# A change to a kernel

A Trainium2 kernel in raw Bass. Each change is traced through the code before it is run; then its result is given, and at the end why.

## The inputs

The reference program's inputs, by name, type and shape:

~~~text
x: float32 [3125, 256]
src: int32 [50000]
dst: int32 [50000]
L0_gnn_W: float32 [256, 256]
L0_gnn_b: float32 [256]
L1_gnn_Wq: float32 [256, 256]
L1_gnn_bq: float32 [256]
L1_gnn_Wk: float32 [256, 256]
L1_gnn_bk: float32 [256]
L1_gnn_Wv: float32 [256, 256]
L1_gnn_bv: float32 [256]
L1_gnn_Wskip: float32 [256, 256]
L1_gnn_bskip: float32 [256]
L1_gnn_Wgate: float32 [1, 768]
L1_gnn_bgate: float32 [1]
L1_gnn_ln_w: float32 [256]
L1_gnn_ln_b: float32 [256]
L1_gnn_prelu_a: float32 []
L2_gnn_weight: float32 [256, 256]
L2_gnn_attn_l: float32 [4, 64]
L2_gnn_attn_r: float32 [4, 64]
L3_gnn_W1: float32 [256, 256]
L3_gnn_b1: float32 [256]
L3_gnn_W2: float32 [256, 256]
L3_gnn_b2: float32 [256]
~~~

## The kernel

This version passes the check below. Parts that the changes do not touch are left out, as marked.

~~~python
from contextlib import ExitStack
import concourse.bass as bass
from concourse import mybir
F32 = mybir.dt.float32
BF16 = mybir.dt.bfloat16
I32 = mybir.dt.int32
ALU = mybir.AluOpType
ACT = mybir.ActivationFunctionType
X_AXIS = mybir.AxisListType.X
P = 128
N = 3125
E = 50000
D = 256
H = 4
HD = D // H
NT = 26
USED = -(-N // P)
TAIL = N - (USED - 1) * P
ROWS = 392
# ... lines 20 to 23 left out
WG = 104
GRP = 8
RING = 2 * GRP
ITER = NW // RING
AW = D + 2 * H
BIG = 1.0e30
EPS = 1e-5
NPAIR = NT // 2
TABLES = 4
SW = D + 1
def ds(at, count):
    return slice(at, at + count) if isinstance(at, int) else bass.ds(at, count)
def pipeline(engine, steps):
    lead, lag = max(a for a, _ in steps), min(a for a, _ in steps)
    def peeled(rounds):
        for i in rounds:
            for ahead, step in steps:
                if 0 <= i + ahead < NPAIR:
                    step(i + ahead)
    peeled(range(-lead, -lag))
    with engine.Fori(0, NPAIR - lead + lag) as i:
        for ahead, step in steps:
            step(i + (ahead - lag))
    peeled(range(NPAIR - lead, NPAIR - lag))
def gnn_kernel(nc, x, edges, edges_t, w_all, w_l2, bias, attn, wgate, scalars, out):
    ctx = ExitStack()
    with ctx:
        def sb(name, shape, dt=F32):
            return ctx.enter_context(nc.sbuf_tensor(name, shape, dt))
        def sem(name):
            return ctx.enter_context(nc.semaphore(name))
# ... lines 55 to 59 left out
        l2_table = table("l2_table", AW)
# ... lines 61 to 64 left out
        feat = sb("feat", [P, NT, D])
        acc = [sb(f"acc{n}", [P, NT, AW]) for n in range(2)]
        aux = sb("aux", [P, NT, D])
# ... lines 68 to 71 left out
        w_sb = sb("w_sb", [P, 2, 7 * D])
        w2_sb = sb("w2_sb", [P, 2, AW])
        bias_bc = sb("bias_bc", [P, 9 * D])
        wgate_bc = sb("wgate_bc", [P, 3 * D])
        scal_bc = sb("scal_bc", [P, 2])
        stage = sb("stage", [P, 2, D])
# ... lines 78 to 113 left out
        score = sb("score", [P, NW, H])
        stats = sb("stats", [P, NT, 6])
        mv = sb("mv", [P, NT, 2])
        sd = sb("sd", [P, NT])
        rstd = sb("rstd", [P, NT])
# ... lines 119 to 124 stand in the diff
        alpha = sb("alpha", [P, NT, H])
        den4 = sb("den4", [P, NT, H])
        eps_col = sb("eps_col", [P, 1])
# ... lines 128 to 132 left out
        def within(tensor, at, shape, dt=F32):
# ... lines 134 to 143 left out
        NB = NW // 32
# ... lines 145 to 189 left out
        prod = within(pairs, 0, [P, 2, 2 * D])
# ... lines 191 to 196 left out
        ps = ctx.enter_context(nc.psum_tensor("ps", [P, 8, 512], F32))
# ... lines 198 to 201 left out
        l2_stored, rows_stored = sem("l2_stored"), sem("rows_stored")
# ... lines 203 to 209 left out
        rowsf_ready, rowsT_ready, meta_ready = sem("rowsf_ready"), sem("rowsT_ready"), sem("meta_ready")
        deg_ready, deg_rooted = sem("deg_ready"), sem("deg_rooted")
        var_ready, rooted, feat_ready = sem("var_ready"), sem("rooted"), sem("feat_ready")
# ... lines 213 to 219 stand in the diff
        tris_ready, ranks_full, ranks_out = sem("tris_ready"), sem("ranks_full"), sem("ranks_out")
        row_loaded, row_seen, hots_ready = sem("row_loaded"), sem("row_seen"), sem("hots_ready")
        looked_up, rank_ready, edge_put = sem("looked_up"), sem("rank_ready"), sem("edge_put")
# ... lines 223 to 227 left out
        dve_seq = sem("dve_seq")
        pool_steps = sem("pool_steps")
        idx_staged = sem("idx_staged")
        staged = sem("staged")
        turned = sem("turned")
        xT_ready = sem("xT_ready")
        projected = sem("projected")
# ... lines 235 to 240 stand in the diff
        mask_ready = [sem(f"mask_ready{n}") for n in range(4)]
        summed = {n: sem(f"summed{n}") for n in (AGG0, ATT)}
        added = {n: sem(f"added{n}") for n in (AGG0, ATT)}
# ... lines 244 to 252 left out
        XW, Q, K, V, SKIP, L2P, L3P = range(7)
# ... lines 254 to 257 left out
        def one(t, tile):
            return t[:, ds(tile, 1), 0:D].rearrange("p a b -> p (a b)")
        def two(t, p, width=D):
            return t[:, ds(p * 2, 2), 0:width]
# ... lines 262 to 265 left out
        def _(sp):
# ... lines 267 to 277 left out
            sp.dma_start(w_sb[:], w_all.rearrange("(k p) n -> p k n", p=P)).then_inc(in_w, 16)
            sp.dma_start(w2_sb[:, :, 0:D], w_l2.rearrange("(k p) n -> p k n", p=P)).then_inc(in_w, 16)
            sp.dma_start(bias_bc[:], bias.partition_broadcast(P)).then_inc(in_w, 16)
            sp.dma_start(attn_bc.rearrange("p a b -> p (a b)"), attn.partition_broadcast(P)).then_inc(in_w, 16)
            sp.dma_start(wgate_bc[:], wgate.partition_broadcast(P)).then_inc(in_w, 16)
            sp.dma_start(scal_bc[:], scalars.partition_broadcast(P)).then_inc(in_w, 16)
            def store(table_ap, src, done):
                sp.dma_start(table_ap.rearrange("(t p) f -> p t f", p=P), src).then_inc(done, 16)
            sp.wait_ge(zeros_ready, 1)
            for t in sums:
                sp.dma_start(t.rearrange("(t p) f -> p t f", p=P),
                             zeros.unsqueeze(1).to_broadcast([P, NT + 1, SW])).then_inc(cleared, 16)
# ... lines 290 to 292 left out
            with sp.If_ne(unsorted, 0):
# ... lines 294 to 296 left out
                with sp.Fori(0, FULL_ROWS) as j:
                    sp.wait_ge(row_seen, j)
                    load_row(bass.ds(j, 1))
# ... lines 300 to 304 left out
            store(y0_table, aux[:], y0_stored)
            with sp.Fori(0, NPAIR) as p:
                sp.wait_ge(evacuated, p * 2 + (Q * NT + 4))
                sp.dma_start(q_table.rearrange("(t p) f -> p t f", p=P)[:, bass.ds(p * 2, 2), :],
                             acc[0][:, bass.ds(p * 2, 2), 0:D]).then_inc(q_stored, 16)
            with sp.Fori(0, NT) as t:
# ... lines 311 to 318 stand in the diff
                sp.dma_start(src_row[:, half, :, :].rearrange("p w e -> p (w e)"),
                             src_rows[start_row, :].rearrange("w e -> (w e)").partition_broadcast(P)
# ... lines 321 to 325 left out
            with sp.Fori(0, ITER - 1) as i:
                for half in range(2):
                    sp.wait_ge(same_ready, i * 2 + (half + 1))
                    load_sources(bass.ds(i * RING + (2 + half) * GRP, GRP), half)
# ... lines 330 to 340 left out
            sp.wait_ge(out_ready, 1)
            sp.dma_start(out[0:HALF * P, :].rearrange("(t p) f -> p t f", p=P),
                         feat[:, 0:HALF, :]).then_inc(out_stored, 16)
            sp.wait_ge(out_ready, 2)
            sp.dma_start(out[HALF * P:(USED - 1) * P, :].rearrange("(t p) f -> p t f", p=P),
                         feat[:, HALF:USED - 1, :]).then_inc(out_stored, 16)
            sp.dma_start(out[(USED - 1) * P:N, :], feat[0:TAIL, USED - 1, :]).then_inc(out_stored, 16)
            sp.wait_ge(out_stored, 48)
        @block.gpsimd
        def _(pool):
# ... lines 351 to 394 left out
            def gathers(loop, table_ap, free, per_group, later):
                before = GATHERS.index(loop) * NGRP
                with pool.Fori(0, ITER) as i:
                    for half in range(2):
                        pool.wait_ge(free, i * (2 * per_group) + (half * per_group + later))
                        pool.sem_inc(pool_steps, 1)
                        pool.tensor_copy(idx_stage[:, half, :],
                                         srcT[:, bass.ds(i * RING + half * GRP, GRP)]).then_inc(idx_staged, 1)
                        pool.wait_ge(idx_staged, i * 2 + (before + half + 1))
                        pool.sem_inc(pool_steps, 1)
                        for j in range(GRP):
                            slot = half * GRP + j
                            pool.indirect_dma_start(
                                out=ring[:, slot, 0:D], out_offset=None, in_=table_ap,
                                in_offset=bass.IndirectOffsetOnAxis(ap=idx_stage[:, half, j:j + 1], axis=0),
# ... lines 410 to 412 left out
            pool.sem_inc(kept, 2)
            with pool.Fori(0, NPAIR) as p:
                for a in range(2):
                    pool.wait_ge(staged, p * 2 + (Q * NT + a + 1))
                    pool.tensor_copy(feat[:, bass.ds(p * 2 + a, 1), :].rearrange("p a b -> p (a b)"),
                                     stage[:, a, :]).then_inc(kept, 1)
            pool.wait_ge(q_stored, 16 * NPAIR)
            gathers(SCORE, q_table, scored, 4, 0)
# ... lines 421 to 427 stand in the diff
                                        ).then_inc(l2_got, 16)
                pool.indirect_dma_start(out=ral[:, t, :], out_offset=None, in_=al_table,
                                        in_offset=bass.IndirectOffsetOnAxis(ap=l2_idx[:, 0, t:t + 1], axis=0),
                                        ).then_inc(l2_got, 16)
            pool.wait_ge(y3_ready, 1)
# ... lines 433 to 435 left out
            with pool.Fori(0, ITER) as i:
                for half in range(2):
                    pool.wait_ge(idx_ready, i * 2 + (half + 1))
                    pool.sem_inc(pool_steps, 1)
                    for j in range(GRP):
# ... lines 441 to 443 left out
                        pool.sem_inc(pool_steps, 1)
                        pool.wait_ge(summed_in[n], i * (16 * RING // TABLES) + 16 * (slot // TABLES))
                        pool.sem_inc(pool_steps, 1)
# ... lines 447 to 450 left out
                        if j == TABLES - 1:
                            pool.sem_inc(group_in, 1)
        @block.scalar
        def _(act):
            act.wait_ge(const_ready, 9)
            def turn_nodes(proj, features):
                base = proj * NT
                if features:
                    act.wait_ge(feat_ready, features)
                else:
                    act.wait_ge(kept, 2 + NT)
                with act.Fori(0, NPAIR) as i:
                    for a in range(2):
                        nc.scalar.copy(stage[:, a, :], feat[:, bass.ds(i * 2 + a, 1), :]
                                       .rearrange("p a b -> p (a b)")).then_inc(staged, 1)
                    for a in range(2):
                        act.wait_ge(turned, i * 2 + (base + a + 1))
                        act.wait_ge(projected, i * 2 + (base + a + 1))
                        nc.scalar.copy(xT[:, a, :, :].rearrange("p k n -> p (k n)"),
                                       ps[:, a, 0:2 * P]).then_inc(xT_ready, 1)
            def blocks_out(first, dst):
                for g in range(NB):
                    act.wait_ge(block_turned, first + g + 1)
                    src = ps[:, (first + g) % 2, 0:P]
                    if len(dst(g).shape) == 3:
                        src = src.rearrange("p (w h) -> p w h", h=H)
                    nc.scalar.copy(dst(g), src).then_inc(block_out, 1)
            def root(n):
                act.wait_ge(var_ready, n)
                nc.scalar.activation(sd[:], mv[:, :, 1], ACT.Sqrt, bias=eps_col[:, 0:1]).then_inc(rooted, 1)
            act.sem_inc(evacuated, 2)
            act.wait_ge(in_x, 32)
            with act.Fori(0, NPAIR) as i:
                for a in range(2):
                    nc.scalar.copy(stage[:, a, :], feat[:, bass.ds(i * 2 + a, 1), :]
                                   .rearrange("p a b -> p (a b)")).then_inc(staged, 1)
                for a in range(2):
                    act.wait_ge(turned, i * 2 + (a + 1))
                    act.wait_ge(projected, i * 2 + (a + 1))
                    nc.scalar.copy(xT[:, a, :, :].rearrange("p k n -> p (k n)"),
                                   ps[:, a, 0:2 * P]).then_inc(xT_ready, 1)
                for a in range(2):
                    act.wait_ge(projected, i * 2 + (a + 3))
                    nc.scalar.copy(aux[:, bass.ds(i * 2 + a, 1), :].rearrange("p a b -> p (a b)"),
                                   ps[:, 2 + a, 0:D]).then_inc(evacuated, 1)
            act.wait_ge(deg_ready, 1)
            nc.scalar.activation(dsq[:], deg[:], ACT.Sqrt, bias=ones[:, 0:1]).then_inc(deg_rooted, 1)
            act.wait_ge(dinv_ready, 1)
            act.wait_ge(evacuated, 2 + NT)
            for t in range(HALF, NT):
                nc.scalar.mul(aux[:, t, :], aux[:, t, :], dinv[:, t:t + 1]).then_inc(y0_ready, 1)
            blocks_out(0, lambda g: turnedT[:, g, :])
            def deviation(u, src):
                def step(p):
                    act.wait_ge(mean_made, p + (u * NPAIR + 1))
                    act.wait_ge(sd_made, p + u * NPAIR)
                    for a in range(2):
                        ins = nc.scalar.activation(squares[:, a, :], one(src, p * 2 + a), ACT.Square,
                                                   bias=less_mean[:, ds(p * 2 + a, 1)],
                                                   accum_out=square_sums[:, a:a + 1])
                    ins.then_inc(squared, 1)
                    act.wait_ge(squared, p + (u * NPAIR + 1))
# ... lines 513 to 524 stand in the diff
                return step
            def turned_out(proj):
                def step(p):
                    for a in range(2):
                        act.wait_ge(turned, p * 2 + (proj * NT + a + 1))
                        act.wait_ge(projected, p * 2 + (proj * NT + a + 1))
# ... lines 531 to 538 stand in the diff
                for side in range(2):
                    for half in range(2):
                        act.wait_ge(maskT_full[SCORE], i * 4 + (side * 2 + half + 1))
# ... lines 542 to 544 left out
                    if side == 0:
                        nc.scalar.copy(stage[:, 0, :], one(feat, i)).then_inc(staged, 1)
                    else:
# ... lines 548 to 550 left out
                        act.wait_ge(projected, i + (V * NT + 3))
                        nc.scalar.copy(one(acc[1], i), ps[:, 7, 0:D]).then_inc(evacuated, 1)
# ... lines 553 to 555 left out
            nc.scalar.activation(turnedT, turnedT, ACT.Exp, scale=HD ** -0.5).then_inc(exps_ready, 1)
            blocks_out(2 * NB, lambda g: score[:, g * 32:g * 32 + 32, :])
            with act.Fori(0, NT) as t:
                nc.scalar.copy(stage[:, 0, :], one(feat, t)).then_inc(staged, 1)
                act.wait_ge(turned, t + (SKIP * NT + 1))
                nc.scalar.copy(xT[:, 0, :, :].rearrange("p k n -> p (k n)"),
# ... lines 562 to 577 stand in the diff
                for side in range(2):
                    for half in range(2):
                        act.wait_ge(maskT_full[SPREAD], i * 4 + (side * 2 + half + 1))
                        act.wait_ge(row_full, i * RING + side * GRP)
                        nc.scalar.copy(maskT[:, half * 4:half * 4 + 4, :].rearrange("p a b -> p (a b)"),
                                       ps[:, half, :]).then_inc(maskT_ready[SPREAD], 1)
                    act.wait_ge(group_in, i * 2 + side)
# ... lines 585 to 592 stand in the diff
            pe.wait_ge(ones_ready, 1)
            pe.sem_inc(projected, 2)
            def project(proj, w, c0, n):
                base = proj * NT
                with pe.Fori(0, NPAIR) as i:
                    for a in range(2):
                        pe.wait_ge(staged, i * 2 + (base + a + 1))
                        pe.transpose(ps[:, a, 0:P], stage[:, a, 0:P], ident[:])
                        pe.transpose(ps[:, a, P:2 * P], stage[:, a, P:2 * P], ident[:]).then_inc(turned, 1)
                    for a in range(2):
                        pe.wait_ge(xT_ready, i * 2 + (base + a + 1))
                        pe.wait_ge(evacuated, i * 2 + (base + a + 1))
                        pe.matmul(ps[:, 2 + a, 0:n], xT[:, a, 0, :], w[:, 0, c0:c0 + n], start=True, stop=False)
                        pe.matmul(ps[:, 2 + a, 0:n], xT[:, a, 1, :], w[:, 1, c0:c0 + n],
                                  start=False, stop=True).then_inc(projected, 1)
            def turn_blocks(first, src):
                for g in range(NB):
                    if first + g >= 2:
                        pe.wait_ge(block_out, first + g - 1)
                    pe.transpose(ps[:, (first + g) % 2, 0:P], src(g), ident[:]).then_inc(block_turned, 1)
# ... lines 613 to 618 left out
            def aggregate(loop, banks, width, beside=None):
                before = GATHERS.index(loop) * ITER * 16
                pe.sem_inc(summed[loop], RING)
# ... lines 622 to 702 left out
            pe.wait_ge(evacuated, 2 + NT)
# ... lines 704 to 710 left out
            def turn(proj):
                def step(p):
                    for a in range(2):
                        pe.wait_ge(staged, p * 2 + (proj * NT + a + 1))
                        pe.wait_ge(xT_ready, p * 2 + (proj * NT + a - 1))
                        pe.transpose(ps[:, a, 0:P], stage[:, a, 0:P], ident[:])
                        pe.transpose(ps[:, a, P:2 * P], stage[:, a, P:2 * P], ident[:]).then_inc(turned, 1)
                return step
            def product(proj, w, c0, n):
                def step(p):
                    for a in range(2):
                        pe.wait_ge(xT_ready, p * 2 + (proj * NT + a + 1))
                        pe.wait_ge(evacuated, p * 2 + (proj * NT + a + 1))
                        pe.matmul(ps[:, 2 + a, 0:n], xT[:, a, 0, :], w[:, 0, c0:c0 + n], start=True, stop=False)
# ... lines 725 to 731 stand in the diff
                    pe.wait_ge(staged, t + (proj * NT + 1))
                    pe.wait_ge(xT_ready, t + proj * NT)
                    pe.transpose(ps[:, bank, 0:P], stage[:, 0, 0:P], ident[:])
                    pe.transpose(ps[:, bank, P:2 * P], stage[:, 0, P:2 * P], ident[:]).then_inc(turned, 1)
                else:
                    pe.wait_ge(xT_ready, t + (proj * NT + 1))
                    pe.wait_ge(evacuated, t + (proj * NT + 2))
                    to = ps[:, bank + 1, 0:D]
                    pe.matmul(to, xT[:, 0, 0, :], w_sb[:, 0, c0:c0 + D], start=True, stop=False)
                    pe.matmul(to, xT[:, 0, 1, :], w_sb[:, 1, c0:c0 + D], start=False, stop=False)
                    pe.matmul(to, ones[0:1, :], bias_bc[0:1, its_bias * D:(its_bias + 1) * D], start=False,
                              stop=True).then_inc(projected, 1)
            pe.wait_ge(evacuated, 2 + (K + 1) * NT)
            pe.sem_inc(k_ready, 4)
            tile_regs = [pe.alloc_register(f"k_tile{j}") for j in range(GRP)]
            with pe.Fori(0, ITER) as i:
                for half in range(2):
# ... lines 749 to 751 left out
                    for j in range(GRP):
                        if j % 2 == 0:
                            pe.wait_ge(scored, i * 8 + (half * 4 + j // 2 + 1))
                        mm = pe.matmul(ps[:, 2 + j // 2, (j % 2) * D:(j % 2 + 1) * D], maskT[:, j, :],
                                       aux[:, bass.ds(tiles[j], 1), :].rearrange("p a b -> p (a b)"),
# ... lines 757 to 765 left out
            turn_blocks(2 * NB, lambda g: turnedT[:, g, :])
            def skip(t, step):
                if step % 4 == 0:
# ... lines 769 to 775 stand in the diff
                for half in range(2):
                    pe.load(tile_regs, tile_i[0:1, bass.ds(i * RING + half * GRP, GRP)])
                    tiles = [pe.snap(r, min_val=0, max_val=NT - 1) for r in tile_regs]
# ... lines 779 to 797 left out
        def _(v):
            chain = [0]
            def link(ins):
                chain[0] += 1
                ins.then_inc(dve_seq, 1)
                v.wait_ge(dve_seq, chain[0])
            def bias(n, count=1):
                return bias_bc[:, n * D:(n + count) * D]
            def over_tiles(row, tiles=NT):
                return row.unsqueeze(1).to_broadcast([P, tiles, row.shape[-1]])
# ... lines 808 to 825 left out
            with v.Fori(0, NPAIR) as i:
                for group in range(4):
                    v.wait_ge(counted, i * 4 + (group + 1))
                    for j in range(GRP):
                        ins = v.tensor_scalar(at_place[:, group, j, :], iota_b,
# ... lines 831 to 848 left out
            with v.If_ne(unsorted, 0):
# ... lines 850 to 860 left out
                def rank_row(j, at, n, loaded, before):
# ... lines 862 to 874 left out
                    then(v.scalar_tensor_tensor(out=rank_of[0:n, :], in0=ps[0:n, 4, 0:NT], scalar=1.0,
                                                in1=tile_hot[0:n, :], op0=ALU.mult, op1=ALU.mult,
                                                accum_out=rank_f[0:n, 1:2]), j)
# ... lines 878 to 913 left out
            for g in range(4):
                ins = v.tensor_scalar(tile_diag[:, g, :], ident[0:WG, 0:WG], tcol[:, g:g + 1], None, ALU.mult)
# ... lines 916 to 928 left out
            def evacuate(proj, write):
                base = proj * NT
                with v.Fori(0, NPAIR) as i:
                    for a in range(2):
                        v.wait_ge(projected, i * 2 + (base + a + 3))
                        write(a, lambda t: t[:, bass.ds(i * 2 + a, 1), :].rearrange("p a b -> p (a b)")
                              ).then_inc(evacuated, 1)
                v.wait_ge(evacuated, 2 + base + NT)
# ... lines 937 to 958 left out
            def per_node(col, width=D):
                return col.unsqueeze(2).to_broadcast([P, NT, width])
# ... lines 961 to 977 left out
            def spread_ends(rows, n):
                for side, e in enumerate((0, P - 1)):
                    ins = v.tensor_tensor(ends[:, side, :, :], lane[:].unsqueeze(1).to_broadcast([P, NB, 32]),
# ... lines 981 to 1011 left out
            def layernorm(src, dst, tiles=NT):
                norms[0] += 1
                for t in range(tiles):
                    ins = v.bn_stats(stats[:, t, :], src[:, t, :])
                link(ins)
                for t in range(tiles):
                    ins = v.bn_aggr(mv[:, t, :], stats[:, t, :])
                link(ins)
                v.sem_inc(var_ready, 1)
                v.wait_ge(rooted, norms[0])
                link(v.reciprocal(rstd[:], sd[:]))
                for t in range(tiles):
                    ins = v.tensor_scalar(dst[:, t, :], src[:, t, :], mv[:, t, 0:1], rstd[:, t:t + 1],
                                          ALU.subtract, ALU.mult)
                link(ins)
            a0, a1 = acc[0][:, :, 0:D], acc[1][:, :, 0:D]
            v.wait_ge(y0_stored, 16)
            aggregate(AGG0)
            def merge(p):
                v.tensor_tensor(two(acc[0], p), two(acc[0], p), two(acc[1], p), ALU.add).then_inc(merged, 1)
            def negated_mean(u):
                def step(p):
                    v.wait_ge(summed_up, p + (u * NPAIR + 1))
                    v.tensor_scalar(less_mean[:, ds(p * 2, 2)], feature_sums[:], -1.0 / D, None,
                                    ALU.mult).then_inc(mean_made, 1)
                return step
            def scale(u):
                def step(p):
                    v.wait_ge(sd_made, p + (u * NPAIR + 1))
                    v.reciprocal(rstd[:, ds(p * 2, 2)], sd[:, ds(p * 2, 2)]).then_inc(rstd_made, 1)
                    v.wait_ge(rstd_made, p + (u * NPAIR + 1))
                    v.scalar_tensor_tensor(out=shift[:, ds(p * 2, 2)], in0=less_mean[:, ds(p * 2, 2)], scalar=1.0,
                                           in1=rstd[:, ds(p * 2, 2)], op0=ALU.mult,
                                           op1=ALU.mult).then_inc(scale_made, 1)
                return step
            def residual(p):
                v.wait_ge(relued, p + 1)
                for a in range(2):
                    t = p * 2 + a
                    ins = v.scalar_tensor_tensor(out=one(acc[0], t), in0=one(acc[0], t), scalar=1.0,
                                                 in1=one(feat, t), op0=ALU.mult, op1=ALU.add,
                                                 accum_out=feature_sums[:, a:a + 1])
                ins.then_inc(summed_up, 1)
            def relu_scaled(p):
                v.wait_ge(merged, p + 1)
                for a in range(2):
                    ins = v.tensor_scalar(one(acc[0], p * 2 + a), one(acc[0], p * 2 + a),
                                          dinv[:, ds(p * 2 + a, 1)], 0.0, ALU.mult, ALU.max)
                ins.then_inc(relued, 1)
            def q_out(p):
                for a in range(2):
# ... lines 1063 to 1069 stand in the diff
                for q in range(4):
                    slot = half * GRP + 2 * q
                    for n in range(2):
# ... lines 1073 to 1076 left out
                    v.tensor_tensor(prod[:, q % 2, :].rearrange("p (a b) -> p a b", a=2),
                                    ps[:, 2 + q, :].rearrange("p (a b) -> p a b", a=2),
                                    ring[:, slot:slot + 2, 0:D],
                                    ALU.mult).then_inc(prod_ready, 1)
# ... lines 1081 to 1084 left out
            v.sem_inc(scored, 4)
# ... lines 1086 to 1105 left out
            for side in range(2):
                ins = v.tensor_tensor(placed[:, side, :, :], lane[:].unsqueeze(1).to_broadcast([P, NB, 32]),
                                      carry[:, side, :].rearrange("p (b n) -> p b n", n=32), ALU.mult)
            link(ins)
            link(v.tensor_reduce(carry_in.rearrange("p s b -> p (s b)"),
                                 placed.rearrange("p s b n -> p (s b) n"), X_AXIS, ALU.add))
            for side, e in enumerate((0, P - 1)):
                ins = v.tensor_tensor(runT[:, :, e], runT[:, :, e], carry_in[:, side, :], ALU.max)
            link(ins)
            row_maxima(runT)
            link(v.tensor_tensor(turnedT, turnedT, runT, ALU.subtract))
            v.sem_inc(less_m, 1)
# ... lines 1118 to 1123 stand in the diff
                    v.wait_ge(got[half * GRP + n], i * 16 + (2 * ITER * 16 + 16))
                    if n == 0:
                        v.tensor_copy(ring[:, half * GRP:(half + 1) * GRP, D:D + H],
                                      score[:, bass.ds(at, GRP), :])
                    if n % 2 == 1:
                        slot = half * GRP + n - 1
                        rows = ring[:, slot:slot + 2, 0:D].rearrange("p w (h d) -> p w h d", d=HD)
                        v.tensor_tensor(rows, rows,
# ... lines 1132 to 1172 stand in the diff
            link(v.tensor_tensor(ral[:], ral[:], acc[1][:, :, D:D + H], ALU.add))
            link(v.tensor_scalar(alpha[:], ral[:], 0.0, 0.01, ALU.min, ALU.mult))
            link(v.scalar_tensor_tensor(out=ral[:], in0=ral[:], scalar=0.0, in1=alpha[:], op0=ALU.max, op1=ALU.add))
            link(v.tensor_reduce(small[:, 3, :], ral[:], X_AXIS, ALU.max))
            link(v.tensor_tensor(ral[:], ral[:], per_node(small[:, 3, :], H), ALU.subtract))
            v.sem_inc(l2_logits, 1)
            v.wait_ge(l2_exps, 1)
            link(v.tensor_reduce(small[:, 3, :], alpha[:], X_AXIS, ALU.add))
            link(v.reciprocal(small[:, 3, :], small[:, 3, :]))
            link(v.tensor_tensor(alpha[:], alpha[:], per_node(small[:, 3, :], H), ALU.mult))
            for h in range(H):
                ins = v.tensor_tensor(a1[:, :, h * HD:(h + 1) * HD], a1[:, :, h * HD:(h + 1) * HD],
                                      per_node(alpha[:, :, h], HD), ALU.mult)
            link(ins)
            link(v.tensor_reduce(tmp64, a1.rearrange("p t (h d) -> p t d h", d=HD), X_AXIS, ALU.add))
            for h in range(H):
                ins = v.tensor_tensor(aux[:, :, h * HD:(h + 1) * HD], feat[:, :, h * HD:(h + 1) * HD],
                                      tmp64, ALU.add)
            link(ins)
# ... lines 1192 to 1198 stand in the diff
                return v.tensor_tensor(at(aux), ps[:, 2 + a, D:2 * D], bias(7), ALU.add)
            evacuate(L3P, l3_out)
            link(v.memset(acc[0][:, :, D:SW], 1.0))
            link(v.memset(srcf[:, NW:], 0.0))
            link(v.tensor_copy(srcf[:, 0:NW], srcT[:]))
            v.sem_inc(y3_ready, 1)
            v.sem_inc(srcf_ready, 1)
            v.wait_ge(tri_ready, 1)
            shape3 = [P, GRP, P]
            def make_same(side, at):
                v.tensor_tensor(same, src_row[:, side, :, :], srcf[:, at].unsqueeze(2).to_broadcast(shape3),
# ... lines 1210 to 1213 left out
            v.tensor_tensor(earlier, same, before_tri.unsqueeze(1).to_broadcast(shape3),
                            ALU.mult).then_inc(same_ready, 1)
            def spread(i, half):
# ... lines 1217 to 1219 left out
                at = bass.ds(i * RING + half * GRP, GRP)
# ... lines 1221 to 1223 left out
                v.scalar_tensor_tensor(out=to_spare2, in0=ps[:, 6, 0:GRP], scalar=0.5, in1=to_spare,
                                       op0=ALU.is_gt, op1=ALU.mult).then_inc(idx_steps, 1)
                v.wait_ge(same_made, i * 2 + (half + 2))
                v.tensor_tensor(earlier, same, before_tri.unsqueeze(1).to_broadcast(shape3),
                                ALU.mult).then_inc(same_ready, 1)
                v.wait_ge(idx_steps, i * 4 + (half * 2 + 2))
                v.wait_ge(group_in, i * 2 + half)
                v.tensor_tensor(idx_stage[:, half, :], srcf[:, at], to_spare2, ALU.add).then_inc(idx_ready, 1)
# ... lines 1232 to 1248 left out
def kernel(**inputs):
# ... lines 1250 to 1253 left out
    rows = np.zeros((ROWS * P, 2), np.int32)
# ... lines 1255 to 1261 left out
    bias = np.concatenate([f[n] for n in ("L0_gnn_b", "L1_gnn_bq", "L1_gnn_bv", "L1_gnn_bk", "L1_gnn_bskip",
# ... lines 1263 to 1277 left out
~~~

## The check

Each version is built for the chip and then run in the instruction-level simulator with its race detector on. The run must end, and the outputs must be finite and agree with the reference within bounds. A version can fail by a data race, a semaphore race, a deadlock, NaN or inf, wrong values, a read of memory that it has not written, or a refusal by the build. The simulator fills memory that was never written with NaN and refuses most reads of bytes that still belong to an earlier tile. The race detector takes semaphore waits and drains, with what follows from them, as order. Queue order serves between TensorE's matmuls and transposes, except in the row-tile case below; on another engine it does not order a compute instruction's write after an earlier compute instruction's read, whatever the distance. It also counts as data races, when nothing orders them, two engines on one PSUM bank and 32-partition quadrant, reads included; two matmuls from different row tiles of one tiling mode into one bank and quadrant; and two Pool instructions in which different Q7 cores both read or both write the same 16 partitions, the cores being counted from each operand's start partition. A wait on an engine's compute instruction covers its earlier compute instructions. Most reads of SBUF or PSUM bytes last written under another tensor's name are refused, padding included.

## Change 1, to the kernel above

~~~diff
--- before.py
+++ after.py
@@ -119,6 +119,10 @@
         less_mean = sb("less_mean", [P, NT])
         feature_sums = sb("feature_sums", [P, 2])
         square_sums = sb("square_sums", [P, 2])
+        skip_logit = sb("skip_logit", [P, NT])
+        agg_logit = sb("agg_logit", [P, 2])
+        gate = sb("gate", [P, NT])
+        less_slope = sb("less_slope", [P, 1])
         shift = sb("shift", [P, NT])
         small = sb("small", [P, 4, NT])
         ral = sb("ral", [P, NT, H])
@@ -213,7 +217,7 @@
         logit_ready, gate_ready = sem("logit_ready"), sem("gate_ready")
         l2_logits, l2_exps = sem("l2_logits"), sem("l2_exps")
         y0_ready = sem("y0_ready")
-        l2_ready, y3_ready, out_ready = sem("l2_ready"), sem("y3_ready"), sem("out_ready")
+        y3_ready, out_ready = sem("y3_ready"), sem("out_ready")
         dinv_ready = sem("dinv_ready")
         runs_cleared, in_runs, falls_ready = sem("runs_cleared"), sem("in_runs"), sem("falls_ready")
         order_known, rows_copied = sem("order_known"), sem("rows_copied")
@@ -235,6 +239,11 @@
         evacuated = sem("evacuated")
         merged, relued, summed_up = sem("merged"), sem("relued"), sem("summed_up")
         mean_made, squared, sd_made = sem("mean_made"), sem("squared"), sem("sd_made")
+        gate_in_made, gate_made, differed = sem("gate_in_made"), sem("gate_made"), sem("differed")
+        agg_made, agg_merged, logits_made = sem("agg_made"), sem("agg_merged"), sem("logits_made")
+        normed, weighted, biased = sem("normed"), sem("weighted"), sem("biased")
+        negated, rectified, dens_ready = sem("negated"), sem("rectified"), sem("dens_ready")
+        gated = sem("gated")
         rstd_made, scale_made, kept = sem("rstd_made"), sem("scale_made"), sem("kept")
         block_turned, block_out = sem("block_turned"), sem("block_out")
         AGG0, SCORE, ATT, SPREAD = range(4)
@@ -311,8 +320,10 @@
                 sp.wait_ge(evacuated, t + (V * NT + 3))
                 sp.dma_start(v_table.rearrange("(t p) f -> p t f", p=P)[:, bass.ds(t, 1), :],
                              acc[1][:, bass.ds(t, 1), 0:D]).then_inc(v_stored, 16)
-            sp.wait_ge(l2_ready, 1)
-            store(l2_table, acc[0][:], l2_stored)
+            with sp.Fori(0, NPAIR) as p:
+                sp.wait_ge(evacuated, p * 2 + (L2P * NT + 4))
+                sp.dma_start(l2_table.rearrange("(t p) f -> p t f", p=P)[:, bass.ds(p * 2, 2), :],
+                             acc[0][:, bass.ds(p * 2, 2), :]).then_inc(l2_stored, 16)
             with nc.allow_non_contiguous_dma(reason="16 bytes of each node, once"):
                 store(al_table, acc[0][:, :, D + H:AW], l2_stored)
             def load_sources(start_row, half):
@@ -421,7 +432,22 @@
             pool.wait_ge(scored, 4 + NW // 2)
             pool.wait_ge(v_stored, 16 * NT)
             gathers(ATT, v_table, summed[ATT], GRP, GRP)
-            pool.wait_ge(l2_stored, 32)
+            pool.wait_ge(dens_ready, 1)
+            with pool.Fori(0, NPAIR) as p:
+                pool.tensor_tensor(two(acc[0], p), two(acc[0], p), two(acc[1], p), ALU.add).then_inc(agg_merged, 1)
+            def add_bias(p):
+                pool.wait_ge(weighted, p + 1)
+                pool.tensor_tensor(two(acc[0], p), two(acc[0], p),
+                                   bias_bc[:, 6 * D:7 * D].unsqueeze(1).to_broadcast([P, 2, D]),
+                                   ALU.add).then_inc(biased, 1)
+            def keep(nth, proj):
+                def step(p):
+                    for a in range(2):
+                        pool.wait_ge(staged, p * 2 + (proj * NT + a + 1))
+                        pool.tensor_copy(one(feat, p * 2 + a), stage[:, a, :]).then_inc(kept, 1)
+                return step
+            pipeline(pool, [(3, add_bias), (0, keep(1, L2P))])
+            pool.wait_ge(l2_stored, 16 * (NPAIR + 1))
             for t in range(USED):
                 pool.indirect_dma_start(out=acc[1][:, t, :], out_offset=None, in_=l2_table,
                                         in_offset=bass.IndirectOffsetOnAxis(ap=l2_idx[:, 1, t:t + 1], axis=0),
@@ -513,12 +539,12 @@
                     nc.scalar.activation(sd[:, ds(p * 2, 2)], square_sums[:], ACT.Sqrt, scale=1.0 / D,
                                          bias=eps_col[:, 0:1]).then_inc(sd_made, 1)
                 return step
-            def normalise_to_stage(u, proj, src):
+            def normalise_to_stage(u, nth, proj, src):
                 def step(p):
                     act.wait_ge(scale_made, p + (u * NPAIR + 1))
                     for a in range(2):
                         act.wait_ge(turned, p * 2 + (proj * NT + a - 1))
-                        act.wait_ge(kept, p * 2 + (u * NT + a + 1))
+                        act.wait_ge(kept, p * 2 + (nth * NT + a + 1))
                         nc.scalar.activation(stage[:, a, :], one(src, p * 2 + a), ACT.Identity,
                                              scale=rstd[:, ds(p * 2 + a, 1)],
                                              bias=shift[:, ds(p * 2 + a, 1)]).then_inc(staged, 1)
@@ -531,8 +557,7 @@
                         nc.scalar.copy(xT[:, a, :, :].rearrange("p k n -> p (k n)"),
                                        ps[:, a, 0:2 * P]).then_inc(xT_ready, 1)
                 return step
-            pipeline(act, [(1, deviation(0, acc[0])), (0, normalise_to_stage(0, Q, acc[0])),
-                           (-1, turned_out(Q))])
+            pipeline(act, [(-1, turned_out(Q)), (1, deviation(0, acc[0])), (0, normalise_to_stage(0, 0, Q, acc[0]))])
             turn_nodes(K, 0)
             act.sem_inc(maskT_ready[SCORE], 2)
             with act.Fori(0, ITER) as i:
@@ -562,16 +587,26 @@
                                ps[:, 0, 0:2 * P]).then_inc(xT_ready, 1)
                 act.wait_ge(projected, t + (SKIP * NT + 3))
                 nc.scalar.copy(one(aux, t), ps[:, 1, 0:D]).then_inc(evacuated, 1)
-            act.wait_ge(logit_ready, 1)
-            nc.scalar.activation(small[:, 2, :], small[:, 0, :], ACT.Sigmoid,
-                                 bias=scal_bc[:, 1:2]).then_inc(gate_ready, 1)
-            root(1)
-            root(2)
-            turn_nodes(L2P, 1)
+            def open_gate(p):
+                act.wait_ge(gate_in_made, p + 1)
+                nc.scalar.activation(gate[:, ds(p * 2, 2)], gate[:, ds(p * 2, 2)], ACT.Sigmoid,
+                                     bias=scal_bc[:, 1:2]).then_inc(gate_made, 1)
+            def normalise(p):
+                act.wait_ge(scale_made, p + (NPAIR + 1))
+                for a in range(2):
+                    ins = nc.scalar.activation(one(acc[0], p * 2 + a), one(acc[0], p * 2 + a), ACT.Identity,
+                                               scale=rstd[:, ds(p * 2 + a, 1)], bias=shift[:, ds(p * 2 + a, 1)])
+                ins.then_inc(normed, 1)
+            def negative_part(p):
+                act.wait_ge(biased, p + 1)
+                nc.scalar.activation(two(aux, p), two(acc[0], p), ACT.Relu, scale=-1.0).then_inc(negated, 1)
+            pipeline(act, [(2, open_gate), (1, deviation(1, acc[0])), (0, normalise)])
+            pipeline(act, [(-1, turned_out(L2P)), (3, negative_part), (1, deviation(2, acc[0])),
+                           (0, normalise_to_stage(2, 1, L2P, acc[0]))])
             act.wait_ge(l2_logits, 1)
             nc.scalar.activation(alpha[:], ral[:], ACT.Exp).then_inc(l2_exps, 1)
-            root(3)
-            turn_nodes(L3P, 2)
+            root(1)
+            turn_nodes(L3P, 1)
             act.sem_inc(maskT_ready[SPREAD], 2)
             act.sem_inc(row_out, 4)
             with act.Fori(0, ITER) as i:
@@ -585,8 +620,8 @@
                     for j in range(GRP):
                         act.wait_ge(row_full, i * RING + (side * GRP + j + 1))
                         nc.scalar.copy(ring[:, side * GRP + j, 0:SW], ps[:, 2 + j % 4, 0:SW]).then_inc(row_out, 1)
-            root(4)
-            root(5)
+            root(2)
+            root(3)
         @block.tensor
         def _(pe):
             pe.wait_ge(const_ready, 9)
@@ -725,7 +760,7 @@
                         pe.matmul(ps[:, 2 + a, 0:n], xT[:, a, 1, :], w[:, 1, c0:c0 + n],
                                   start=False, stop=True).then_inc(projected, 1)
                 return step
-            pipeline(pe, [(0, turn(Q)), (-1, product(Q, w_sb, D, D))])
+            pipeline(pe, [(-1, product(Q, w_sb, D, D)), (0, turn(Q))])
             project(K, w_sb, 3 * D, D)
             def beside(proj, c0, its_bias, t, half, bank):
                 if half == 0:
@@ -769,7 +804,7 @@
                     beside(SKIP, 4 * D, 4, t, step // 4, 0)
             aggregate(ATT, 4, D + H, skip)
             pe.wait_ge(added[ATT], 4 + NW)
-            project(L2P, w2_sb, 0, AW)
+            pipeline(pe, [(-1, product(L2P, w2_sb, 0, AW)), (0, turn(L2P))])
             project(L3P, w_sb, 5 * D, 2 * D)
             pe.wait_ge(y3_ready, 1)
             with pe.Fori(0, ITER) as i:
@@ -1063,7 +1098,7 @@
                     v.wait_ge(projected, p * 2 + (Q * NT + a + 3))
                     v.tensor_tensor(one(acc[0], p * 2 + a), ps[:, 2 + a, 0:D], bias(1),
                                     ALU.add).then_inc(evacuated, 1)
-            pipeline(v, [(2, merge), (2, relu_scaled), (1, residual), (1, negated_mean(0)), (0, scale(0)), (-2, q_out)])
+            pipeline(v, [(0, scale(0)), (3, merge), (-2, q_out), (3, relu_scaled), (2, residual), (2, negated_mean(0))])
             v.wait_ge(evacuated, 2 + (Q + 1) * NT)
             evacuate(K, lambda a, at: v.tensor_tensor(at(aux), ps[:, 2 + a, 0:D], bias(3), ALU.add))
             def scores(i, half):
@@ -1118,6 +1153,10 @@
             v.wait_ge(block_out, 3 * NB)
             link(v.memset(acc[0][:], 0.0))
             link(v.memset(acc[1][:], 0.0))
+            link(v.tensor_tensor(wgate_bc[:, 0:D], wgate_bc[:, 0:D], wgate_bc[:, 2 * D:3 * D], ALU.add))
+            link(v.tensor_tensor(wgate_bc[:, D:2 * D], wgate_bc[:, D:2 * D], wgate_bc[:, 2 * D:3 * D],
+                                 ALU.subtract))
+            link(v.tensor_scalar(less_slope[:], scal_bc[:, 0:1], -1.0, None, ALU.mult))
             def attend(i, half):
                 at = i * RING + half * GRP
                 for n in range(GRP):
@@ -1132,41 +1171,67 @@
                                         score[:, bass.ds(i * RING + slot, 2), :].unsqueeze(3)
                                         .to_broadcast([P, 2, H, HD]), ALU.mult).then_inc(ev_ready, 1)
                 add_group(ATT, i, half, D + H, RING, 4, lambda j: 4 + j % 4)
+                if half == 1:
+                    v.wait_ge(evacuated, i + (SKIP * NT + 3))
+                    v.tensor_tensor(prod[:, 0, 0:D], one(aux, i), wgate_bc[:, 0:D], ALU.mult).then_inc(gated, 1)
+                    v.wait_ge(gated, i + 1)
+                    v.tensor_reduce(skip_logit[:, bass.ds(i, 1)], prod[:, 0, 0:D], X_AXIS, ALU.add)
             v.sem_inc(added[ATT], 4)
             mask_loop(ATT, summed[ATT], GRP, 2 * GRP, attend)
             v.wait_ge(added[ATT], 4 + NW)
             v.wait_ge(evacuated, 2 + (SKIP + 1) * NT)
-            heads = lambda t: t.rearrange("p t (h d) -> p t h d", d=HD)
-            link(v.tensor_tensor(acc[0][:, :, 0:D + H], acc[0][:, :, 0:D + H], acc[1][:, :, 0:D + H], ALU.add))
-            link(v.tensor_scalar(den4[:], acc[0][:, :, D:D + H], 1e-30, None, ALU.max))
+            dens = [a[:, :, D:D + H] for a in acc]
+            link(v.tensor_tensor(den4[:], dens[0], dens[1], ALU.add))
+            v.sem_inc(dens_ready, 1)
+            link(v.tensor_scalar(den4[:], den4[:], 1e-30, None, ALU.max))
             link(v.reciprocal(den4[:], den4[:]))
-            for h in range(H):
-                ins = v.tensor_tensor(a0[:, :, h * HD:(h + 1) * HD], a0[:, :, h * HD:(h + 1) * HD],
-                                      per_node(den4[:, :, h], HD), ALU.mult)
-            link(ins)
-            link(v.tensor_tensor(wgate_bc[:, 0:D], wgate_bc[:, 0:D], wgate_bc[:, 2 * D:3 * D], ALU.add))
-            link(v.tensor_tensor(wgate_bc[:, D:2 * D], wgate_bc[:, D:2 * D], wgate_bc[:, 2 * D:3 * D],
-                                 ALU.subtract))
-            link(v.tensor_tensor(a1, aux[:], over_tiles(wgate_bc[:, 0:D]), ALU.mult))
-            link(v.tensor_reduce(small[:, 0, :], a1, X_AXIS, ALU.add))
-            link(v.tensor_tensor(a1, a0, over_tiles(wgate_bc[:, D:2 * D]), ALU.mult))
-            link(v.tensor_reduce(small[:, 1, :], a1, X_AXIS, ALU.add))
-            link(v.tensor_tensor(small[:, 0, :], small[:, 0, :], small[:, 1, :], ALU.add))
-            v.sem_inc(logit_ready, 1)
-            link(v.tensor_tensor(aux[:], aux[:], a0, ALU.subtract))
-            v.wait_ge(gate_ready, 1)
-            link(v.tensor_tensor(aux[:], aux[:], per_node(small[:, 2, :]), ALU.mult))
-            link(v.tensor_tensor(a0, a0, aux[:], ALU.add))
-            layernorm(a0, a0)
-            link(v.tensor_tensor(a0, a0, over_tiles(bias(5)), ALU.mult))
-            link(v.tensor_tensor(a0, a0, over_tiles(bias(6)), ALU.add))
-            link(v.tensor_scalar(aux[:], a0, 0.0, scal_bc[:, 0:1], ALU.min, ALU.mult))
-            link(v.scalar_tensor_tensor(out=a0, in0=a0, scalar=0.0, in1=aux[:], op0=ALU.max, op1=ALU.add))
-            link(v.tensor_tensor(a0, a0, feat[:], ALU.add))
-            layernorm(a0, feat[:])
-            v.sem_inc(feat_ready, 1)
-            evacuate(L2P, lambda a, at: v.tensor_copy(at(acc[0]), ps[:, 2 + a, 0:AW]))
-            v.sem_inc(l2_ready, 1)
+            def gate_logit(p):
+                v.wait_ge(agg_merged, p + 1)
+                rows = two(acc[0], p).rearrange("p t (h d) -> p t h d", d=HD)
+                v.tensor_tensor(rows, rows, den4[:, ds(p * 2, 2), :].unsqueeze(3).to_broadcast([P, 2, H, HD]),
+                                ALU.mult).then_inc(agg_made, 1)
+                v.wait_ge(agg_made, p + 1)
+                for a in range(2):
+                    ins = v.scalar_tensor_tensor(out=prod[:, a, 0:D], in0=one(acc[0], p * 2 + a), scalar=1.0,
+                                                 in1=wgate_bc[:, D:2 * D], op0=ALU.mult, op1=ALU.mult,
+                                                 accum_out=agg_logit[:, a:a + 1])
+                ins.then_inc(logits_made, 1)
+                v.tensor_tensor(two(aux, p), two(aux, p), two(acc[0], p), ALU.subtract).then_inc(differed, 1)
+                v.wait_ge(logits_made, p + 1)
+                v.tensor_tensor(gate[:, ds(p * 2, 2)], agg_logit[:], skip_logit[:, ds(p * 2, 2)],
+                                ALU.add).then_inc(gate_in_made, 1)
+            def mix(p):
+                v.wait_ge(gate_made, p + 1)
+                v.wait_ge(differed, p + 1)
+                for a in range(2):
+                    t = p * 2 + a
+                    ins = v.scalar_tensor_tensor(out=one(acc[0], t), in0=one(aux, t), scalar=gate[:, ds(t, 1)],
+                                                 in1=one(acc[0], t), op0=ALU.mult, op1=ALU.add,
+                                                 accum_out=feature_sums[:, a:a + 1])
+                ins.then_inc(summed_up, 1)
+            pipeline(v, [(0, scale(1)), (2, gate_logit), (1, mix), (1, negated_mean(1))])
+            def weight(p):
+                v.wait_ge(normed, p + 1)
+                v.tensor_tensor(two(acc[0], p), two(acc[0], p),
+                                bias(5).unsqueeze(1).to_broadcast([P, 2, D]), ALU.mult).then_inc(weighted, 1)
+            def rectify(p):
+                v.wait_ge(negated, p + 1)
+                v.scalar_tensor_tensor(out=two(acc[0], p), in0=two(acc[0], p), scalar=0.0, in1=two(feat, p),
+                                       op0=ALU.max, op1=ALU.add).then_inc(rectified, 1)
+                v.wait_ge(rectified, p + 1)
+                for a in range(2):
+                    t = p * 2 + a
+                    ins = v.scalar_tensor_tensor(out=one(acc[0], t), in0=one(aux, t), scalar=less_slope[:, 0:1],
+                                                 in1=one(acc[0], t), op0=ALU.mult, op1=ALU.add,
+                                                 accum_out=feature_sums[:, a:a + 1])
+                ins.then_inc(summed_up, 1)
+            def l2_out(p):
+                for a in range(2):
+                    v.wait_ge(projected, p * 2 + (L2P * NT + a + 3))
+                    v.tensor_copy(acc[0][:, ds(p * 2 + a, 1), :].rearrange("p a b -> p (a b)"),
+                                  ps[:, 2 + a, 0:AW]).then_inc(evacuated, 1)
+            pipeline(v, [(0, scale(2)), (5, weight), (-2, l2_out), (2, rectify), (2, negated_mean(2))])
+            v.wait_ge(kept, 2 + 2 * NT)
             v.wait_ge(l2_got, 2 * USED * 16)
             link(v.memset(acc[1][:, USED:, :], 0.0))
             link(v.memset(ral[:, USED:, :], 0.0))
@@ -1192,7 +1257,7 @@
             layernorm(aux[:], feat[:])
             v.sem_inc(feat_ready, 1)
             link(v.tensor_tensor(bias(7), bias(7), bias(8), ALU.add))
-            v.wait_ge(l2_stored, 32)
+            v.wait_ge(l2_stored, 16 * (NPAIR + 1))
             acc0_features = acc[0][:, :, 0:D]
             def l3_out(a, at):
                 v.tensor_copy(at(acc0_features), ps[:, 2 + a, 0:D])
~~~

### Trace

1. The hunks in order.
   - Adds `skip_logit`, `agg_logit`, `gate` and `less_slope`: 104+8+104+4 = 220 bytes per partition.
   - Removes `l2_ready` and adds 13 semaphores.
   - SP stores `l2_table` by pairs.
   - Pool merges `acc`, adds bias 6, copies `stage` to `feat`, and waits `l2_stored` 16·14.
   - ACT: `normalise_to_stage` takes `nth`, the Q pipeline is reordered, the gate, norm and negative stages are new, and the roots are renumbered.
   - PE: Q is reordered and L2P is pipelined (banks 0-3).
   - DVE: Q is reordered, the `wgate_bc` preparation moves up, `attend` computes the skip logit, and there are two new pipelines. It waits `kept` 2+2·NT and `l2_stored` 224.

2. Space and names. The growth is small and the full sum is not printed. Each new column is written first: `less_slope` by a linked `tensor_scalar`, `skip_logit` by the ATT reduce, `agg_logit` by `accum_out`, and `gate` by the DVE add before ACT reads it.

3. SP stores. `evacuated` holds 2+130 = 132 after SKIP. The wait `p*2 + (L2P*NT + 4)` is 134 at p=0, 146 at p=6 and 158 at p=12, which is exactly the pair's two increments. The `al_table` store follows the wait for 158. Thirteen stores plus one give 224, and both waiters ask for the full sum.

4. Q pipeline on DVE. Iteration i runs scale(i), merge(i+3), q_out(i-2), relu_scaled(i+3), residual(i+2), negated_mean(i+2). Can residual(i+2) overwrite `feature_sums` while negated_mean(i+1) still reads it? Its own wait `relued` i+3 is old. In the head, relu_scaled waits `merged` on a merge issued after that read. From i=0 on, `scale` waits `rstd_made` on a reciprocal issued after it. At i=10, where merge has stopped, that reciprocal still stands between.

5. Q order on PE and ACT. PE runs turn(0), then product(i), turn(i+1) for 12 trips, then product(12). ACT runs turned_out(i-1), deviation(i+1), normalise(i). turned_out(i-1) needs turn(i-1), already issued, and product(i-2). product(i-1) then needs xT of i-1 and q_out(i-2). DVE iteration i reaches q_out(i-2) with scale(i-2) long done, and deviation(i+1) needs negated_mean(i+1) of DVE iteration i-1. No cycle appears.

6. ATT addition. The wait `evacuated` i+(SKIP·NT+3) is 107 at i=0 and 132 at i=25, matching ACT's copies of `aux`. Could it hang? ACT's copy depends on PE's `beside` of the same trip, at steps 0 and 4 of `skip`. The wait stands after `add_group` for half 1. The body of `add_group` and the placing of steps are left out. PE's printed waits in `beside` need only `staged`, `xT_ready` and the previous `evacuated`, so no printed line gives a cycle.

7. `prod` in ATT. The write-to-read order is closed by `gated` i+1. The next trip's write must follow the reduce's read. Before it, the printed path passes two `add_group` calls. Sums from PE for that trip depend on `ev_ready`, raised by DVE after the reduce; the wait itself is in left-out lines. Which other views share `pairs` during ATT is also left out, though SCORE already used `prod` beside the masks. Nothing printed shows a conflict.

8. Merge on Pool. DVE waits `added[ATT]`, links the denominators and raises `dens_ready`. Pool then adds columns 0:D only, while the denominators are columns D:D+H. gate_logit(p) waits `agg_merged` p+1. The later gather into `acc[1]` follows `l2_stored`, which descends from every `agg_merged`.

9. Gate pipeline. DVE: gate_logit(0); gate_logit(1), mix(0), mean(0); then scale(i), gate_logit(i+2), mix(i+1), mean(i+1). ACT: open_gate(i+2), deviation(i+1), normalise(i). scale(0) needs deviation(0), which ACT issued in its previous round. mix(1) needs open_gate(1), also issued. At the end scale(12) feeds normalise(12). `prod` and `agg_logit` of p-1 are freed by the wait `agg_made` p+1. `feature_sums` is freed by scale's waits, or at mix(0) by gate_logit(1)'s. mix waits `differed`, so the read of `acc[0]` is finished before it is overwritten.

10. Values. `wgate_bc[:, 0:D]` = w0+w2 and `D:2D` = w1-w2 are linked before ATT. mix gives agg + g·(skip-agg). The leaky part is max(x,0)+feat - slope·relu(-x), equal to the old form. For a zero denominator, 0 times 1e30 is 0.

11. Statistics. `mean_made`, `summed_up`, `sd_made`, `rstd_made`, `scale_made` and `squared` each rise by 13 per use; u=1 waits from 14 and u=2 from 27. Does ACT's in-place normalise overwrite rows its own deviation reads? ACT waits `squared` inside deviation, and `scale_made` later, so the read has ended. Rewriting `less_mean`, `rstd` or `shift` of pair p always follows the earlier reader through `normed`, `negated` or `sd_made`.

12. L2 pipeline for deadlock. DVE i: scale(i), weight(i+5), l2_out(i-2), rectify(i+2), mean(i+2). ACT i: turned_out(i-1), negative_part(i+3), deviation(i+1), stage(i). Pool i: bias(i+3), keep(i).
    - rectify(i+2) needs ACT i-1, which needs bias(i+2) of Pool i-1, after keep(i-4) to keep(i-2); these need scale(i-2).
    - weight(i+2) was in DVE i-3.
    - l2_out(i-2) needs product(i-2), needing turned_out(i-2) of ACT i-1 and l2_out(i-3).

    The Pool order in the line above is corrected here: bias(i+2) precedes keep(i-1), so keep(i-2) is the last one before it. The head rounds start with weight(0) to weight(2) before rectify(0), and bias(0) needs only weight(0). All close.

13. Stage, xT and banks. `kept` is 28 after the first use. The wait at p=0 is 27 and 28, at p=1 29 and 30, and at p=12 51 and 52, each meaning the previous pair's copy. `turned` at p=0 asks 129 and 130; ACT had already waited 130 in SKIP. PE's first transpose into bank 1 must follow ACT's SKIP read of it: `staged` is raised by a later ACT instruction, which covers that read. The product at p=1 waits `evacuated` 133, the copy out of bank 2. The L2 output is 264 fp32 columns, inside one bank; the Trainium skill's page on PSUM gives 512.

14. Removed waits. `feat_ready` for L2P is gone, and L3P now waits 1, raised by the first remaining `layernorm`. Three layernorms match root(1), root(2), root(3), assuming no unprinted call. DVE's `kept` ≥ 54 equals 2+52, so Pool's `feat` writes precede that layernorm and ACT's reuse of `stage`.

15. Legality. Pool touches only SBUF, as the PSUM page of the Trainium skill requires. The broadcast operands have at most four dimensions. Relu with an immediate scale follows the printed Exp form.

16. Weighing. No fault emerges from the printed lines. The riskiest new access is the ATT write of `prod`, closed in trip by `gated` and between trips by the waits around `add_group`, whose body is unseen. The forecast is a pass.

Verdict before the run: it passes the check (chance of passing: 77 in 100).

### Result

The version passed the check.

## Why change 1 passed

A near version failed with a data race:

~~~text
RaceCondition: Single-core race (core 0)
READ(feat) without proper synchronization with prior op WRITE(feat) which is Pool instruction #1501, but this READ is only synchronized with Pool instructions through #1500.
Prior Instruction I-652 :  PL TensorCopy wait:S[staged]>=155 out=[dt.float32@feat_set+6144:[[6656, 128], [1, 256]]] in=[dt.float32@stage_set:[[512, 128], [1, 256]]]  update:S[kept]++1
Current Instruction I-5270 : DVE TensorTensor wait:S[dve_seq]>=98 out=[dt.float32@aux_set:[[6656, 128], [256, 26], [1, 64]]] in=[dt.float32@feat_set:[[6656, 128], [256, 26], [1, 64]], dt.float32@acc0_set:[[6864, 128], [1, 1664]]] op=AluOpType.add 
~~~

From that version to this one:

~~~diff
--- before.py
+++ after.py
@@ -1232,4 +1232,5 @@
                                   ps[:, 2 + a, 0:AW]).then_inc(evacuated, 1)
             pipeline(v, [(0, scale(2)), (5, weight), (-2, l2_out), (2, rectify), (2, negated_mean(2))])
+            v.wait_ge(kept, 2 + 2 * NT)
             v.wait_ge(l2_got, 2 * USED * 16)
             link(v.memset(acc[1][:, USED:, :], 0.0))
~~~

The easiest place to break is the last pair of Pool's `keep(1, L2P)`. The old pass had DVE itself write `feat` in `layernorm(a0, feat[:])`. Now Pool copies `stage` to `feat`, and DVE later reads `feat` in the add of `tmp64` into `aux`. ACT's `kept` waits reach only 52 (24+26+2), which is 2+26+24, so pair 11. Nothing on ACT waits for pair 12.

`v.wait_ge(kept, 2 + 2 * NT)` asks 54 = 2+26+26, the full count, before that read. The near version lacks only this line. Its message names the Pool TensorCopy waiting `staged` ≥ 155 = 24+130+1, which is p=12, a=0, against the DVE TensorTensor that reads `feat` into `aux`, ordered only through Pool instruction 1500. The copy for a=1 (156) is likely open too.

`l2_got` does not help. Pool issues the gathers after the copies, but their waits descend from `l2_stored`, `evacuated` and `staged`, and through `staged` from `kept` only up to 52, which leaves out the copies of pair 12. The message shows that issue after the copy did not count as its completion. The Trainium skill's GPSIMD page likewise says a Pool instruction's completion gates only what waits on its semaphore.

On a chip. No chip run of this version is shown, and a pass in the simulator leaves that open.

The trace in hindsight. The forecast was right. Step 14 decided it: 54 = 2+52 puts every Pool write of `feat` before DVE goes on. It named only "that layernorm" and missed the earlier `feat` read in the add into `aux`, the one in the message; the same wait covers it. Step 12 is incomplete at "weight(0) to weight(2) before rectify(0)": with leads 5 and 2, weight(3) also precedes it. Step 11's "u=1 waits from 14 and u=2 from 27" is incomplete: the `sd_made` wait in `deviation` starts at 13 and 26. Step 16 ranked `prod` riskiest and did not weigh the pair-12 copies. Steps 6 and 7 rested on the unseen `add_group`, and step 14 on unseen `layernorm` calls; the pass settles those doubts for the checker.

To carry over. When a copy that feeds a later reader moves to another engine inside a pipeline, count the reader's wait up to the last trip: back-pressure waits stop short of it (here by one pair), and a DMA issued after the copy, with no wait or drain for the copy before it, does not stand for its completion.
